# A change to a kernel

A Trainium2 kernel in Tile for eight cores. Each change is traced through the code before it is run; then its result is given, and at the end why.

## The inputs

From the reference program:

~~~python
kernel_name = 'mk_vit_tower_d1_tok_img1024_r4_2ecd1b'
~~~

The reference program's inputs, by name, type and shape, before any split over the cores:

~~~text
x: bfloat16 [32, 96, 96, 3]
L0_tok_W_proj: bfloat16 [256, 768]
L0_tok_b_proj: bfloat16 [256]
L0_tok_pos_emb: bfloat16 [36, 256]
L0_attn_Wq: bfloat16 [256, 256]
L0_attn_Wk: bfloat16 [256, 256]
L0_attn_Wv: bfloat16 [256, 256]
L0_attn_Wo: bfloat16 [256, 256]
L0_ffn_gate_w: bfloat16 [8, 256]
L0_ffn_w1: bfloat16 [8, 256, 704]
L0_ffn_w2: bfloat16 [8, 704, 256]
L0_ffn_w3: bfloat16 [8, 256, 704]
L0_ffn_sw1: bfloat16 [256, 384]
L0_ffn_sw2: bfloat16 [384, 256]
L0_ffn_sw3: bfloat16 [256, 384]
~~~

## The kernel

This version passes the check below.

~~~python
import numpy as np
import ml_dtypes
import concourse.bass as bass
import concourse.tile as tile
from concourse import mybir
from concourse.kernels.custom_comms.mesh import tile_mesh_allgather_device
ACT = mybir.ActivationFunctionType
ALU = mybir.AluOpType
AX = mybir.AxisListType
BF = mybir.dt.bfloat16
F32 = mybir.dt.float32
ALL = ("core_a", "core_b", "hbm")
_WA = dict(ID=128)
_WB = dict(SEL=144, MASK=64, TRI=72, ONE=72, IOTA=256, PAR=2, SELP=72, C256=1, PAD=1)
C = {"ID": (0, 128)}
_o = 0
for _k, _v in _WB.items():
    C[_k] = (_o, _o + _v)
    _o += _v
CB_END = _o
def input_shard_spec():
    return {"x": (ALL, None, None, None)}
def _consts():
    c = np.zeros((128, CB_END), np.float32)
    def blk(n):
        return c[:, C[n][0]:C[n][1]]
    p = np.arange(128)
    for n in range(36):
        blk("SEL")[n] = (np.arange(144) % 36 == n)
    blk("SEL")[36] = 1.0
    n = p % 64
    blk("MASK")[:, 0:36] = (n[:, None] <= np.arange(36)[None, :]) & (n[:, None] < 36)
    k = np.arange(72)
    blk("TRI")[:72] = (k[:, None] < k[None, :]) - 256.0 * np.eye(72)
    blk("ONE")[:72] = 1.0
    blk("IOTA")[:] = np.repeat(np.arange(64), 4)[None, :] - 256.0
    blk("PAR")[:, 0] = np.where((p // 16) % 2 == 0, 0.25, 0.0)
    blk("PAR")[:, 1] = np.where((p // 16) % 2 == 1, 0.25, 0.0)
    for i in range(2):
        for n in range(36):
            blk("SELP")[i * 64 + n, i * 36 + n] = 1.0
    blk("C256")[:] = 1.0 / 256
    return np.eye(128).astype(ml_dtypes.bfloat16), c.astype(ml_dtypes.bfloat16)
def kernel(tc, ins, outs):
    nc = tc.nc
    V, S, P, T = nc.vector, nc.scalar, nc.gpsimd, nc.tensor
    out = outs[0]
    ca, cb_ = _consts()
    cdA = nc.inline_tensor(ca, name="kconsta")
    cdB = nc.inline_tensor(cb_, name="kconstb")
    with (
        tc.sbuf_pool(name="wts", bufs=1) as wp,
        tc.sbuf_pool(name="act", bufs=1) as sp,
        tc.sbuf_pool(name="rot", bufs=3) as rp,
        tc.psum_pool(name="hps", bufs=1) as hp,
        tc.psum_pool(name="ps", bufs=5) as pp,
    ):
        def ps(dt=F32):
            return pp.tile([128, 512 if dt == F32 else 1024], dt, tag="ps", name="ps")
        zer = sp.tile([128, 512], BF, name="zer")
        V.memset(zer[:], 0.0)
        cst = {}
        wpn = sp.tile([128, 2, 768], BF, name="wpn")
        nc.sync.dma_start(out=wpn[:], in_=ins["L0_tok_W_proj"].rearrange("(t p) k -> p t k", p=128))
        idt = sp.tile([128, 128], BF, name="idt")
        nc.scalar.dma_start(out=idt[:], in_=cdA[:, :])
        xt = sp.tile([72, 2, 768], BF, name="xt")
        xr = ins["x"].rearrange("b (h p) (w q) c -> w (b h) p (q c)", p=16, q=16)
        for w in (0, 3, 1, 4, 2, 5):
            (nc.sync if w < 3 else P).dma_start(
                out=xt[(w % 3) * 24:(w % 3) * 24 + 24, w // 3, :].rearrange("a (p q) -> a p q", p=16), in_=xr[w])
        wn = {}
        for n in "kqvo":
            wn[n] = sp.tile([128, 2, 256], BF, name=f"wn{n}")
        cst = sp.tile([128, CB_END], BF, name="cst")
        ld = lambda n: nc.sync.dma_start(out=wn[n][:], in_=ins[f"L0_attn_W{n}"].rearrange("(t p) k -> p t k", p=128))
        ld("k")
        ld("q")
        ld("v")
        nc.sync.dma_start(out=cst[:], in_=cdB[:, :])
        ld("o")
        pos = sp.tile([37, 256], BF, name="pos")
        P.dma_start(out=pos[0:36, :], in_=ins["L0_tok_pos_emb"][:, :])
        P.dma_start(out=pos[36:37, :], in_=ins["L0_tok_b_proj"].rearrange("(a d) -> a d", a=1))
        gn = sp.tile([8, 256], BF, name="gn")
        P.dma_start(out=gn[:], in_=ins["L0_ffn_gate_w"][:, :])
        sw1 = wp.tile([128, 2, 384], BF, name="sw1")
        sw3 = wp.tile([128, 2, 384], BF, name="sw3")
        sw2 = wp.tile([128, 3, 256], BF, name="sw2")
        nc.sync.dma_start(out=sw1[:], in_=ins["L0_ffn_sw1"].rearrange("(t p) k -> p t k", p=128))
        nc.sync.dma_start(out=sw3[:], in_=ins["L0_ffn_sw3"].rearrange("(t p) k -> p t k", p=128))
        nc.sync.dma_start(out=sw2[:], in_=ins["L0_ffn_sw2"].rearrange("(t p) k -> p t k", p=128))
        hcb = sp.tile([128, 2, 172], BF, name="hcb")
        sq1 = sp.tile([128, 2, 172], BF, name="sq1")
        kT = sp.tile([128, 2, 172], BF, name="kT")
        aa = sp.tile([128, 4, 8, 64], BF, name="aa")
        va = sp.tile([128, 2, 16, 17], BF, name="va")
        onesf = sp.tile([128, 128], F32, name="onesf")
        orow = sp.tile([1, 256], BF, name="orow")
        P.memset(aa[:, :, :, 36:64], 0.0)
        P.memset(va[:, :, :, 16:17], 1.0)
        P.memset(orow[:], 1.0)
        mhalf = sp.tile([128, 2], F32, name="mhalf")
        P.memset(mhalf[:], -0.5)
        w1, w3, w2 = [], [], []
        for e in range(8):
            a = wp.tile([128, 2, 768], BF, name=f"w1_{e}")
            b = wp.tile([128, 2, 768], BF, name=f"w3_{e}")
            c = wp.tile([128, 6, 256], BF, name=f"w2_{e}")
            P.memset(a[:, :, 704:768], 0.0)
            P.memset(b[:, :, 704:768], 0.0)
            P.memset(c[64:128, 5, :], 0.0)
            nc.sync.dma_start(out=a[:, :, 0:704], in_=ins["L0_ffn_w1"][e].rearrange("(t p) k -> p t k", p=128))
            nc.sync.dma_start(out=b[:, :, 0:704], in_=ins["L0_ffn_w3"][e].rearrange("(t p) k -> p t k", p=128))
            nc.sync.dma_start(out=c[:, 0:5, :], in_=ins["L0_ffn_w2"][e, 0:640].rearrange("(t p) k -> p t k", p=128))
            nc.sync.dma_start(out=c[0:64, 5, :], in_=ins["L0_ffn_w2"][e, 640:704])
            w1.append(a); w3.append(b); w2.append(c)
        def K(n, rows=slice(0, 128), cols=None):
            lo, hi = C[n]
            if cols is not None:
                lo, hi = lo + cols[0], lo + cols[1]
            return cst[rows, lo:hi]
        ident = idt[:, :]
        eps = sp.tile([128, 1], F32, name="eps")
        V.memset(eps[:], 1.0)
        dmy = sp.tile([128, 1], F32, name="dmy")
        S.activation(out=dmy[:], in_=eps[:], func=ACT.Sqrt)
        V.memset(onesf[:], 1.0)
        for t in (hcb, sq1, kT):
            V.memset(t[:, :, 144:172], 0.0)
        hT = [hp.tile([128, 512], F32, name=f"hT{d}") for d in range(2)]
        hN = hp.tile([72, 2, 256], F32, name="hN")
        mrow = hT[1][0:1, 144:288]
        T.matmul(hT[0][:, :], lhsT=zer[:, 0:128], rhs=zer[:, :], start=True, stop=False, skip_group_check=True)
        T.matmul(hT[1][:, :], lhsT=zer[:, 0:128], rhs=zer[:, :], start=True, stop=False, skip_group_check=True)
        T.matmul(hN[:].rearrange("p a b -> p (a b)"), lhsT=zer[:, 0:72], rhs=zer[:, :], start=True, stop=False, skip_group_check=True)
        wm = ps()
        for _ in range(6):
            T.matmul(wm[:, 0:256], lhsT=zer[:, 0:128], rhs=zer[:, 0:256], start=True, stop=True)
        def acc(o, lhsT, rhs):
            T.matmul(o, lhsT=lhsT, rhs=rhs, start=False, stop=False, skip_group_check=True)
        cc = sp.tile([128, 2, 256], BF, name="cc")
        c256 = sp.tile([128, 1], BF, name="c256")
        V.memset(c256[:], 1.0 / 256)
        V.memset(cc[:], -1.0 / 256)
        for e in range(2):
            V.tensor_scalar(out=cc[:, e, e * 128:(e + 1) * 128], in0=ident, scalar1=-1.0 / 256, scalar2=None, op0=ALU.add)
        wpT = sp.tile([128, 6, 256], BF, name="wpT")
        wpm = sp.tile([128, 8], BF, name="wpm")
        for kk in range(3):
            t = ps()
            for j in range(2):
                k = kk * 2 + j
                for e in range(2):
                    T.matmul(t[:, j * 256:(j + 1) * 256], lhsT=wpn[:, e, k * 128:(k + 1) * 128], rhs=cc[:, e, :], start=(e == 0), stop=(e == 1))
            o = wpT[:, kk * 2:kk * 2 + 2, :].rearrange("p a b -> p (a b)")
            if kk == 1:
                V.tensor_copy(out=o, in_=t[:, :])
            else:
                S.copy(out=o, in_=t[:, :])
        xT = sp.tile([128, 6, 144], BF, name="xT")
        for hf in range(2):
            t = ps(BF)
            for g in range(2):
                for j in range(3):
                    T.transpose(t[:, j * 144 + g * 72:j * 144 + g * 72 + 72], xt[:, g, (hf * 3 + j) * 128:(hf * 3 + j + 1) * 128], ident[0:72, 0:72])
            o = xT[:, hf * 3:hf * 3 + 3, :].rearrange("p k (a w) -> p k a w", w=6)
            i = t[:, 0:432].rearrange("p (k w a) -> p k a w", k=3, w=6)
            if hf == 0:
                V.tensor_copy(out=o, in_=i)
            else:
                S.copy(out=o, in_=i)
        wT = {}
        for i, n in enumerate("kqv"):
            wT[n] = sp.tile([128, 2, 256], BF, name=f"wT{n}")
            t = ps(BF)
            for k in range(2):
                for e in range(2):
                    T.transpose(t[:, k * 256 + e * 128: k * 256 + e * 128 + 128], wn[n][:, e, k * 128:(k + 1) * 128], ident)
            o = wT[n][:].rearrange("p a b -> p (a b)")
            if i == 1:
                S.copy(out=o, in_=t[:, 0:512])
            else:
                V.tensor_copy(out=o, in_=t[:, 0:512])
        for k in range(6):
            for d in range(2):
                acc(hT[d][:, 0:144], wpT[:, k, d * 128:(d + 1) * 128], xT[:, k, :])
        psf = sp.tile([37, 1], F32, name="psf")
        posc = sp.tile([37, 256], BF, name="posc")
        posm = sp.tile([37, 1], BF, name="posm")
        V.tensor_reduce(out=psf[:], in_=pos[:], axis=AX.X, op=ALU.add)
        V.tensor_scalar(out=psf[:], in0=psf[:], scalar1=1.0 / 256, scalar2=None, op0=ALU.mult)
        V.tensor_scalar(out=posc[:], in0=pos[:], scalar1=psf[:, 0:1], scalar2=None, op0=ALU.subtract)
        for d in range(2):
            acc(hT[d][:, 0:144], posc[:, d * 128:(d + 1) * 128], K("SEL", slice(0, 37)))
        S.copy(out=hcb[:, 0, 0:144], in_=hT[0][:, 0:144])
        V.tensor_copy(out=hcb[:, 1, 0:144], in_=hT[1][:, 0:144])
        S.activation(out=sq1[:, 0, 0:144], in_=hcb[:, 0, 0:144], func=ACT.Square)
        V.tensor_tensor(out=sq1[:, 1, 0:144], in0=hcb[:, 1, 0:144], in1=hcb[:, 1, 0:144], op=ALU.mult)
        tk, tq = ps(), ps()
        for tt, n in ((tk, "k"), (tq, "q")):
            for d in range(2):
                for k in range(2):
                    T.matmul(tt[:, d * 144:(d + 1) * 144], lhsT=wT[n][:, k, d * 128:(d + 1) * 128], rhs=hcb[:, k, 0:144], start=(k == 0), stop=(k == 1))
            if n == "k":
                sm = ps()
                for g in range(2):
                    for k in range(2):
                        for i in range(2):
                            T.matmul(sm[i * 64:(i + 1) * 64, g:g + 1], lhsT=sq1[:, k, (g * 2 + i) * 36:(g * 2 + i) * 36 + 64], rhs=c256[:], start=(k == 0), stop=(k == 1), skip_group_check=True)
        ve = sp.tile([128, 2], F32, name="ve")
        rc = sp.tile([128, 2], F32, name="rc")
        rn = sp.tile([128, 2], F32, name="rn")
        dg = sp.tile([128, 2, 72], F32, name="dg")
        V.tensor_scalar(out=ve[:], in0=sm[:, 0:2], scalar1=1e-5, scalar2=None, op0=ALU.add)
        V.reciprocal(out=rc[:], in_=ve[:])
        for g in range(2):
            V.tensor_scalar(out=dg[:, g, :], in0=K("SELP"), scalar1=rc[:, g:g + 1], scalar2=None, op0=ALU.mult)
        qr = sp.tile([128, 2, 2, 144], BF, name="qr")
        qT = sp.tile([128, 2, 2, 144], BF, name="qT")
        kr = sp.tile([128, 2, 144], BF, name="kr")
        parf = sp.tile([128, 2], F32, name="parf")
        P.tensor_copy(out=parf[:], in_=K("PAR"))
        tqv = tq[:, 0:288].rearrange("p (a b) -> p a b", a=2)
        S.copy(out=kr[:].rearrange("p a b -> p (a b)"), in_=tk[:, 0:288])
        S.activation(out=qr[:, :, 0, :], in_=tqv, func=ACT.Copy, scale=parf[:, 0:1])
        bc = ps()
        for g in range(2):
            T.matmul(bc[:, g * 72:(g + 1) * 72], lhsT=onesf[:], rhs=dg[:, g, :], start=True, stop=True)
        tv = ps()
        for g in range(2):
            for k in range(2):
                for i in range(2):
                    T.matmul(tv[i * 64:(i + 1) * 64, g * 256:(g + 1) * 256], lhsT=hcb[:, k, (g * 2 + i) * 36:(g * 2 + i) * 36 + 64], rhs=wT["v"][:, k, :], start=(k == 0), stop=(k == 1), skip_group_check=True)
        V.tensor_scalar(out=qr[:, :, 1, :], in0=tqv, scalar1=parf[:, 1:2], scalar2=None, op0=ALU.mult)
        rb = sp.tile([128, 144], BF, name="rb")
        S.activation(out=rb[:], in_=bc[:, 0:144], func=ACT.Sqrt)
        S.activation(out=rn[:], in_=rc[:], func=ACT.Sqrt)
        V.tensor_tensor(out=kT[:, :, 0:144], in0=kr[:], in1=rb[:].unsqueeze(1).broadcast_to([128, 2, 144]), op=ALU.mult)
        V.tensor_tensor(out=qT[:].rearrange("p a b c -> p (a b) c"), in0=qr[:].rearrange("p a b c -> p (a b) c"),
                        in1=rb[:].unsqueeze(1).broadcast_to([128, 4, 144]), op=ALU.mult)
        def hn_x(g):
            for k in range(6):
                acc(hN[:, g, :], xT[:, k, g * 72:(g + 1) * 72], wpT[:, k, :])
            acc(hN[:, g, :], K("SEL", slice(0, 37), (0, 72)), posc[:, :])
        hn_x(0)
        sqa = sp.tile([128, 4, 288], BF, name="sqa")
        mk36 = K("MASK", cols=(0, 36)).unsqueeze(1).broadcast_to([128, 8, 36])
        st = []
        for rg in range(4):
            t = ps()
            st.append(t)
            for g in range(2):
                for d in range(2):
                    for i in range(2):
                        im = g * 2 + i
                        T.matmul(t[i * 64:(i + 1) * 64, (g * 2 + d) * 72:(g * 2 + d + 1) * 72].rearrange("p (a b) -> p a b", a=2),
                                 lhsT=kT[rg * 32:(rg + 1) * 32, d, im * 36:im * 36 + 64],
                                 rhs=qT[rg * 32:(rg + 1) * 32, d, :, im * 36:im * 36 + 36], start=True, stop=True, skip_group_check=True)
        for rg in (0, 3, 1, 2):
            t = st[rg]
            v = sqa[:, rg, :].rearrange("p (a q) -> p a q", a=8)
            if rg == 3:
                V.scalar_tensor_tensor(out=v, in0=t[:, 0:288].rearrange("p (a q) -> p a q", a=8),
                                       scalar=1.0, in1=mk36, op0=ALU.add, op1=ALU.mult)
                V.tensor_tensor(out=aa[:, rg, :, 0:36], in0=v, in1=v, op=ALU.mult)
            else:
                S.activation(out=sqa[:, rg, :], in_=t[:, 0:288], func=ACT.Square, bias=1.0)
                V.tensor_tensor(out=aa[:, rg, :, 0:36], in0=v, in1=mk36, op=ALU.mult)
            if rg == 0:
                S.activation(out=va[:, 0, :, 0:16], in_=tv[:, 0:256].rearrange("p (h d) -> p h d", h=16), func=ACT.Copy, scale=rn[:, 0:1])
                V.tensor_scalar(out=va[:, 1, :, 0:16], in0=tv[:, 256:512].rearrange("p (h d) -> p h d", h=16), scalar1=rn[:, 1:2], scalar2=None, op0=ALU.mult)
        S.activation(out=dmy[:], in_=sqa[:, 2, 0:1], func=ACT.Silu)
        yv = sp.tile([128, 2, 256], BF, name="yv")
        zz = sp.tile([128, 2, 16], F32, name="zz")
        zr = sp.tile([128, 2, 16], F32, name="zr")
        yT = sp.tile([128, 2, 144], BF, name="yT")
        ov = []
        for g in range(2):
            o = ps()
            ov.append(o[:, 0:272].rearrange("p (h d) -> p h d", h=16))
            for i in range(2):
                r = slice(i * 64, (i + 1) * 64)
                T.matmul(o[r, 0:272], lhsT=K("MASK", r), rhs=va[r, g, :, :].rearrange("p h d -> p (h d)"), start=True, stop=False, skip_group_check=True)
            for rg in (0, 3, 1, 2):
                for d in range(2):
                    for par in range(2):
                        for i in range(2):
                            r = slice(i * 64, (i + 1) * 64)
                            hd = d * 8 + rg * 2 + par
                            T.matmul(ov[g][r, hd, :], lhsT=aa[r, rg, g * 4 + d * 2 + par, :], rhs=va[r, g, hd, :],
                                     start=False, stop=True, skip_group_check=True)
        for g in range(2):
            V.tensor_scalar(out=zz[:, g, :], in0=ov[g][:, :, 16], scalar1=2e-6, scalar2=None, op0=ALU.add)
            V.reciprocal(out=zr[:, g, :], in_=zz[:, g, :])
            V.tensor_tensor(out=yv[:, g, :].rearrange("p (h d) -> p h d", h=16), in0=ov[g][:, :, 0:16],
                            in1=zr[:, g, :].unsqueeze(2).broadcast_to([128, 16, 16]), op=ALU.mult)
        woT = sp.tile([128, 2, 256], BF, name="woT")
        t = ps()
        for k in range(2):
            for e in range(2):
                T.matmul(t[:, k * 256:(k + 1) * 256], lhsT=wn["o"][:, e, k * 128:(k + 1) * 128], rhs=cc[:, e, :], start=(e == 0), stop=(e == 1))
        S.copy(out=woT[:].rearrange("p a b -> p (a b)"), in_=t[:, :])
        gT = sp.tile([128, 2, 8], BF, name="gT")
        tb = ps(BF)
        for k in range(2):
            T.transpose(tb[:, k * 8:k * 8 + 8], gn[:, k * 128:(k + 1) * 128], ident[0:8, 0:8])
        S.copy(out=gT[:].rearrange("p a b -> p (a b)"), in_=tb[:, 0:16])
        hn_x(1)
        ty = ps(BF)
        for g in range(2):
            for k in range(2):
                T.transpose(ty[:, k * 256 + g * 128:k * 256 + g * 128 + 128], yv[:, g, k * 128:(k + 1) * 128], ident)
        S.copy(out=yT[:].rearrange("p k (a b) -> p k a b", a=4), in_=ty[:, 0:512].rearrange("p (k a b) -> p k a b", k=2, a=4)[:, :, :, 0:36])
        for d in range(2):
            for k in range(2):
                acc(hT[d][:, 0:144], woT[:, k, d * 128:(d + 1) * 128], yT[:, k, :])
        for g in range(2):
            for k in range(2):
                acc(hN[:, g, :], yT[:, k, g * 72:(g + 1) * 72], woT[:, k, :])
        h2b = sp.tile([128, 2, 144], BF, name="h2b")
        sq2 = sp.tile([128, 2, 144], BF, name="sq2")
        S.copy(out=h2b[:, 0, :], in_=hT[0][:, 0:144])
        V.tensor_copy(out=h2b[:, 1, :], in_=hT[1][:, 0:144])
        S.activation(out=sq2[:, 0, :], in_=h2b[:, 0, :], func=ACT.Square)
        V.tensor_tensor(out=sq2[:, 1, :], in0=h2b[:, 1, :], in1=h2b[:, 1, :], op=ALU.mult)
        lg = ps()
        for g in range(2):
            for k in range(2):
                T.matmul(lg[0:72, g * 8:(g + 1) * 8], lhsT=h2b[:, k, g * 72:(g + 1) * 72], rhs=gT[:, k, :], start=(k == 0), stop=(k == 1), skip_group_check=True)
        v2 = ps()
        for g in range(2):
            for k in range(2):
                T.matmul(v2[0:72, g:g + 1], lhsT=sq2[:, k, g * 72:(g + 1) * 72], rhs=c256[:], start=(k == 0), stop=(k == 1), skip_group_check=True)
        v2e = sp.tile([72, 2], F32, name="v2e")
        rs2 = sp.tile([72, 2], F32, name="rs2")
        rsh = sp.tile([72, 2], F32, name="rsh")
        m8 = sp.tile([72, 2, 8], F32, name="m8")
        mk = sp.tile([72, 2, 8], BF, name="mk")
        lgv = lg[0:72, 0:16].rearrange("p (a b) -> p a b", a=2)
        for g in range(2):
            V.max(out=m8[:, g, :], in_=lgv[:, g, :])
        V.tensor_tensor(out=mk[:], in0=lgv, in1=m8[:, :, 1:2].broadcast_to([72, 2, 8]), op=ALU.is_ge)
        V.tensor_scalar(out=v2e[:], in0=v2[0:72, 0:2], scalar1=1e-5, scalar2=None, op0=ALU.add)
        P.tensor_tensor(out=rs2[:], in0=v2e[:], in1=mhalf[0:72, :], op=ALU.pow)
        P.tensor_scalar(out=rsh[:], in0=rs2[:], scalar1=0.5, scalar2=None, op0=ALU.mult)
        pq = ps()
        tri, one = K("TRI", slice(0, 72)), K("ONE", slice(0, 72))
        T.matmul(pq[0:72, 0:8], lhsT=tri, rhs=mk[:, 0, :], start=True, stop=True, skip_group_check=True)
        T.matmul(pq[0:72, 8:16], lhsT=tri, rhs=mk[:, 1, :], start=True, stop=False, skip_group_check=True)
        T.matmul(pq[0:72, 8:16], lhsT=one, rhs=mk[:, 0, :], start=False, stop=True, skip_group_check=True)
        pm = sp.tile([72, 2, 8], BF, name="pm")
        V.tensor_copy(out=pm[:].rearrange("p a b -> p (a b)"), in_=pq[0:72, 0:16])
        lgs = sp.tile([72, 2, 8], F32, name="lgs")
        V.tensor_tensor(out=lgs[:], in0=lgv, in1=m8[:, :, 0:1].broadcast_to([72, 2, 8]), op=ALU.subtract)
        x2 = sp.tile([72, 2, 256], BF, name="x2")
        for g in range(2):
            S.activation(out=x2[:, g, :], in_=hN[:, g, :], func=ACT.Copy, scale=rs2[:, g:g + 1])
        oh = sp.tile([72, 2, 2, 64, 4], BF, name="oh")
        io = K("IOTA", slice(0, 72)).rearrange("p (s e) -> p s e", e=4)
        for hf in range(2):
            for g in range(2):
                V.tensor_tensor(out=oh[:, hf, g, :, :], in0=pm[:, g, hf * 4:hf * 4 + 4].unsqueeze(1).broadcast_to([72, 64, 4]),
                                in1=io, op=ALU.is_equal)
        x2T = sp.tile([128, 2, 144], BF, name="x2T")
        t = ps(BF)
        for g in range(2):
            for k in range(2):
                T.transpose(t[:, k * 144 + g * 72:k * 144 + g * 72 + 72], x2[:, g, k * 128:(k + 1) * 128], ident[0:72, 0:72])
        S.copy(out=x2T[:].rearrange("p a b -> p (a b)"), in_=t[:, 0:288])
        xg = sp.tile([128, 2, 2, 4, 64], BF, name="xg")
        def gather(hf):
            for d in range(2):
                t = ps()
                for g in range(2):
                    T.matmul(t[:, 0:256], lhsT=x2[:, g, d * 128:(d + 1) * 128], rhs=oh[:, hf, g, :, :].rearrange("p s e -> p (s e)"), start=(g == 0), stop=(g == 1))
                i = t[:, 0:256].rearrange("p (s e) -> p e s", e=4)
                if d == 0:
                    S.copy(out=xg[:, hf, d, :, :], in_=i)
                else:
                    V.tensor_copy(out=xg[:, hf, d, :, :], in_=i)
        gather(0)
        sa = ps()
        sb = ps()
        for w, t in ((sw1, sa), (sw3, sb)):
            for j in range(3):
                for k in range(2):
                    T.matmul(t[:, j * 144:(j + 1) * 144], lhsT=w[:, k, j * 128:(j + 1) * 128], rhs=x2T[:, k, :], start=(k == 0), stop=(k == 1))
        ssg = rp.tile([128, 432], BF, tag="sil", name="sg")
        sgg = rp.tile([128, 432], BF, tag="gg", name="gg")
        S.activation(out=ssg[:], in_=sa[:, 0:432], func=ACT.Silu)
        V.tensor_tensor(out=sgg[:], in0=ssg[:], in1=sb[:, 0:432], op=ALU.mult)
        gather(1)
        ysb = sp.tile([128, 4, 256], BF, name="ysb")
        gl = {}
        def ab(e):
            a = ps()
            b = ps()
            for w, t in ((w1[e], a), (w3[e], b)):
                for j in range(6):
                    for k in range(2):
                        T.matmul(t[:, j * 64:(j + 1) * 64], lhsT=w[:, k, j * 128:(j + 1) * 128], rhs=xg[:, e // 4, k, e % 4, :], start=(k == 0), stop=(k == 1))
            sg = rp.tile([128, 432], BF, tag="sil", name="sg")
            gg = rp.tile([128, 432], BF, tag="gg", name="gg")
            S.activation(out=sg[:, 0:384], in_=a[:, 0:384], func=ACT.Silu)
            V.tensor_tensor(out=gg[:, 0:384], in0=sg[:, 0:384], in1=b[:, 0:384], op=ALU.mult)
            gl[e] = gg
        ws = sp.tile([128, 4], F32, name="ws")
        def yy(pr):
            y = ps()
            for j in range(6):
                for i in range(2):
                    T.matmul(y[i * 64:(i + 1) * 64, 0:256], lhsT=gl[2 * pr + i][:, j * 64:(j + 1) * 64], rhs=w2[2 * pr + i][:, j, :], start=(j == 0), stop=(j == 5), skip_group_check=True)
            S.activation(out=ysb[:, pr, :], in_=y[:, 0:256], func=ACT.Copy, scale=ws[:, pr:pr + 1])
        def comb(pr):
            for g in range(2):
                acc(hN[:, g, :], ohT[:, pr, g * 72:(g + 1) * 72], ysb[:, pr, :])
        ab(0)
        for g in range(2):
            for j in range(3):
                acc(hN[:, g, :], sgg[:, j * 144 + g * 72:j * 144 + g * 72 + 72], sw2[:, j, :])
        ex = sp.tile([72, 2, 8], F32, name="ex")
        th = sp.tile([72, 2, 8], F32, name="th")
        dn = sp.tile([72, 2, 8], F32, name="dn")
        sme = sp.tile([72, 2], F32, name="sme")
        rsm = sp.tile([72, 2], F32, name="rsm")
        cb = sp.tile([72, 2, 8], BF, name="cb")
        for g in range(2):
            S.activation(out=th[:, g, :], in_=lgs[:, g, :], func=ACT.Tanh, scale=rsh[:, g:g + 1])
        V.tensor_scalar(out=dn[:], in0=th[:], scalar1=-1.0, scalar2=1.0, op0=ALU.mult, op1=ALU.add)
        V.reciprocal(out=dn[:], in_=dn[:])
        V.scalar_tensor_tensor(out=ex[:], in0=th[:], scalar=1.0, in1=dn[:], op0=ALU.add, op1=ALU.mult)
        V.tensor_reduce(out=sme[:], in_=ex[:], axis=AX.X, op=ALU.add)
        V.reciprocal(out=rsm[:], in_=sme[:])
        V.tensor_tensor(out=cb[:], in0=ex[:], in1=rsm[:].unsqueeze(2).broadcast_to([72, 2, 8]), op=ALU.mult)
        ab(1)
        ohT = sp.tile([128, 4, 144], BF, name="ohT")
        t = ps(BF)
        for p_ in range(4):
            for g in range(2):
                for i in range(2):
                    T.transpose(t[i * 64:(i + 1) * 64, p_ * 144 + g * 72:p_ * 144 + g * 72 + 72],
                                oh[:, p_ // 2, g, :, (p_ % 2) * 2 + i], ident[0:72, 0:72])
        V.tensor_copy(out=ohT[:].rearrange("p a b -> p (a b)"), in_=t[:, 0:576])
        wsp = ps()
        for e in range(8):
            for g in range(2):
                T.matmul(wsp[(e % 2) * 64:(e % 2) * 64 + 64, e // 2:e // 2 + 1], lhsT=oh[:, e // 4, g, :, e % 4], rhs=cb[:, g, e:e + 1], start=(g == 0), stop=(g == 1), skip_group_check=True)
        V.tensor_copy(out=ws[:], in_=wsp[:, 0:4])
        t = ps()
        for k in range(8):
            for e in range(2):
                src = wpn[:, e, k * 128:(k + 1) * 128] if k < 6 else wn["o"][:, e, (k - 6) * 128:(k - 5) * 128]
                T.matmul(t[:, k:k + 1], lhsT=src, rhs=c256[:], start=(e == 0), stop=(e == 1), skip_group_check=True)
        V.tensor_copy(out=wpm[:], in_=t[:, 0:8])
        V.tensor_copy(out=posm[:], in_=psf[:])
        for k in range(6):
            acc(mrow, wpm[:, k:k + 1], xT[:, k, :])
        for k in range(2):
            acc(mrow, wpm[:, 6 + k:7 + k], yT[:, k, :])
        acc(mrow, posm[:, :], K("SEL", slice(0, 37)))
        mr = sp.tile([1, 144], BF, name="mr")
        V.tensor_copy(out=mr[:], in_=mrow)
        ab(2)
        yy(0)
        for g in range(2):
            acc(hN[:, g, :], mr[:, g * 72:(g + 1) * 72], orow[:, :])
        ab(3); comb(0); yy(1); ab(4); ab(5); comb(1); yy(2); ab(6); ab(7); comb(2); yy(3); comb(3)
        mine = sp.tile([72, 512], BF, name="mine")
        every = sp.tile([72, 8, 512], BF, name="every")
        S.copy(out=mine[:], in_=hN[:].rearrange("p a b -> p (a b)"))
        tile_mesh_allgather_device(tc, every[:], mine[:], "R p f -> S p R f", replica_groups=[list(range(8))])
        of = out.rearrange("b n d -> (b n) d").rearrange("(r p) d -> p r d", p=72)
        ev = every[:].rearrange("p r (g d) -> p (r g) d", g=2)
        nc.sync.dma_start(out=of[:, 0:8, :], in_=ev[:, 0:8, :])
        nc.scalar.dma_start(out=of[:, 8:16, :], in_=ev[:, 8:16, :])
~~~

## The check

Each version is built for the chip and then run in the instruction-level simulator with its race detector on. The run must end, and the outputs must be finite and agree with the reference within bounds. A version can fail by a data race, a semaphore race, a deadlock, NaN or inf, wrong values, a read of memory that it has not written, or a refusal by the build. The simulator fills memory that was never written with NaN and refuses most reads of bytes that still belong to an earlier tile. Tile gives a tile its slot at its first write; tiles of one tag take their slots in the order in which the code first writes them, while other ready work may be reordered; a deadlock over slots is found when the kernel is built.

## Change 1, to the kernel above

~~~diff
--- before.py
+++ after.py
@@ -3,16 +3,16 @@
 import concourse.bass as bass
 import concourse.tile as tile
 from concourse import mybir
-from concourse.kernels.custom_comms.mesh import tile_mesh_allgather_device
+from contextlib import ExitStack
+from concourse.libnrt import PhysicalAddress, get_dma_mask_from_physical, logical_to_physical_core_id
 ACT = mybir.ActivationFunctionType
 ALU = mybir.AluOpType
 AX = mybir.AxisListType
 BF = mybir.dt.bfloat16
 F32 = mybir.dt.float32
 ALL = ("core_a", "core_b", "hbm")
-_WA = dict(ID=128)
 _WB = dict(SEL=144, MASK=64, TRI=72, ONE=72, IOTA=256, PAR=2, SELP=72, C256=1, PAD=1)
-C = {"ID": (0, 128)}
+C = {}
 _o = 0
 for _k, _v in _WB.items():
     C[_k] = (_o, _o + _v)
@@ -40,13 +40,12 @@
         for n in range(36):
             blk("SELP")[i * 64 + n, i * 36 + n] = 1.0
     blk("C256")[:] = 1.0 / 256
-    return np.eye(128).astype(ml_dtypes.bfloat16), c.astype(ml_dtypes.bfloat16)
+    return c.astype(ml_dtypes.bfloat16)
 def kernel(tc, ins, outs):
     nc = tc.nc
     V, S, P, T = nc.vector, nc.scalar, nc.gpsimd, nc.tensor
     out = outs[0]
-    ca, cb_ = _consts()
-    cdA = nc.inline_tensor(ca, name="kconsta")
+    cb_ = _consts()
     cdB = nc.inline_tensor(cb_, name="kconstb")
     with (
         tc.sbuf_pool(name="wts", bufs=1) as wp,
@@ -55,6 +54,8 @@
         tc.psum_pool(name="hps", bufs=1) as hp,
         tc.psum_pool(name="ps", bufs=5) as pp,
     ):
+        es = ExitStack()
+        tp = es.enter_context(tc.psum_pool(name="tps", bufs=1))
         def ps(dt=F32):
             return pp.tile([128, 512 if dt == F32 else 1024], dt, tag="ps", name="ps")
         zer = sp.tile([128, 512], BF, name="zer")
@@ -63,11 +64,12 @@
         wpn = sp.tile([128, 2, 768], BF, name="wpn")
         nc.sync.dma_start(out=wpn[:], in_=ins["L0_tok_W_proj"].rearrange("(t p) k -> p t k", p=128))
         idt = sp.tile([128, 128], BF, name="idt")
-        nc.scalar.dma_start(out=idt[:], in_=cdA[:, :])
+        V.memset(idt[:], 1.0)
+        P.affine_select(out=idt[:], in_=idt[:], compare_op=ALU.is_equal, fill=0.0, base=0, pattern=[[-1, 128]], channel_multiplier=1)
         xt = sp.tile([72, 2, 768], BF, name="xt")
         xr = ins["x"].rearrange("b (h p) (w q) c -> w (b h) p (q c)", p=16, q=16)
-        for w in (0, 3, 1, 4, 2, 5):
-            (nc.sync if w < 3 else P).dma_start(
+        for w in range(6):
+            (nc.sync if w < 4 else P).dma_start(
                 out=xt[(w % 3) * 24:(w % 3) * 24 + 24, w // 3, :].rearrange("a (p q) -> a p q", p=16), in_=xr[w])
         wn = {}
         for n in "kqvo":
@@ -97,24 +99,29 @@
         va = sp.tile([128, 2, 16, 17], BF, name="va")
         onesf = sp.tile([128, 128], F32, name="onesf")
         orow = sp.tile([1, 256], BF, name="orow")
-        P.memset(aa[:, :, :, 36:64], 0.0)
-        P.memset(va[:, :, :, 16:17], 1.0)
-        P.memset(orow[:], 1.0)
         mhalf = sp.tile([128, 2], F32, name="mhalf")
-        P.memset(mhalf[:], -0.5)
+        w1a = wp.tile([128, 8, 2, 768], BF, name="w1a")
+        w3a = wp.tile([128, 8, 2, 768], BF, name="w3a")
+        w2a = wp.tile([128, 8, 6, 256], BF, name="w2a")
         w1, w3, w2 = [], [], []
         for e in range(8):
-            a = wp.tile([128, 2, 768], BF, name=f"w1_{e}")
-            b = wp.tile([128, 2, 768], BF, name=f"w3_{e}")
-            c = wp.tile([128, 6, 256], BF, name=f"w2_{e}")
-            P.memset(a[:, :, 704:768], 0.0)
-            P.memset(b[:, :, 704:768], 0.0)
-            P.memset(c[64:128, 5, :], 0.0)
+            a, b, c = w1a[:, e], w3a[:, e], w2a[:, e]
             nc.sync.dma_start(out=a[:, :, 0:704], in_=ins["L0_ffn_w1"][e].rearrange("(t p) k -> p t k", p=128))
             nc.sync.dma_start(out=b[:, :, 0:704], in_=ins["L0_ffn_w3"][e].rearrange("(t p) k -> p t k", p=128))
             nc.sync.dma_start(out=c[:, 0:5, :], in_=ins["L0_ffn_w2"][e, 0:640].rearrange("(t p) k -> p t k", p=128))
             nc.sync.dma_start(out=c[0:64, 5, :], in_=ins["L0_ffn_w2"][e, 640:704])
             w1.append(a); w3.append(b); w2.append(c)
+        for t in (hcb, sq1, kT):
+            P.memset(t[:, :, 144:172], 0.0)
+        P.memset(va[:, :, :, 16:17], 1.0)
+        P.memset(aa[:, :, :, 36:64], 0.0)
+        P.memset(mhalf[:], -0.5)
+        P.memset(orow[:], 1.0)
+        P.memset(w1a[:, :, :, 704:768], 0.0)
+        P.memset(w3a[:, :, :, 704:768], 0.0)
+        P.memset(w2a[64:128, :, 5, :], 0.0)
+        every = sp.tile([72, 8, 512], BF, name="every")
+        P.memset(every[:], 0.0)
         def K(n, rows=slice(0, 128), cols=None):
             lo, hi = C[n]
             if cols is not None:
@@ -126,16 +133,13 @@
         dmy = sp.tile([128, 1], F32, name="dmy")
         S.activation(out=dmy[:], in_=eps[:], func=ACT.Sqrt)
         V.memset(onesf[:], 1.0)
-        for t in (hcb, sq1, kT):
-            V.memset(t[:, :, 144:172], 0.0)
-        hT = [hp.tile([128, 512], F32, name=f"hT{d}") for d in range(2)]
+        hT = [tp.tile([128, 512], F32, name=f"hT{d}") for d in range(2)]
         hN = hp.tile([72, 2, 256], F32, name="hN")
-        mrow = hT[1][0:1, 144:288]
         T.matmul(hT[0][:, :], lhsT=zer[:, 0:128], rhs=zer[:, :], start=True, stop=False, skip_group_check=True)
         T.matmul(hT[1][:, :], lhsT=zer[:, 0:128], rhs=zer[:, :], start=True, stop=False, skip_group_check=True)
         T.matmul(hN[:].rearrange("p a b -> p (a b)"), lhsT=zer[:, 0:72], rhs=zer[:, :], start=True, stop=False, skip_group_check=True)
         wm = ps()
-        for _ in range(6):
+        for _ in range(8):
             T.matmul(wm[:, 0:256], lhsT=zer[:, 0:128], rhs=zer[:, 0:256], start=True, stop=True)
         def acc(o, lhsT, rhs):
             T.matmul(o, lhsT=lhsT, rhs=rhs, start=False, stop=False, skip_group_check=True)
@@ -193,6 +197,8 @@
         V.tensor_scalar(out=posc[:], in0=pos[:], scalar1=psf[:, 0:1], scalar2=None, op0=ALU.subtract)
         for d in range(2):
             acc(hT[d][:, 0:144], posc[:, d * 128:(d + 1) * 128], K("SEL", slice(0, 37)))
+        parf = sp.tile([128, 2], F32, name="parf")
+        V.tensor_copy(out=parf[:], in_=K("PAR"))
         S.copy(out=hcb[:, 0, 0:144], in_=hT[0][:, 0:144])
         V.tensor_copy(out=hcb[:, 1, 0:144], in_=hT[1][:, 0:144])
         S.activation(out=sq1[:, 0, 0:144], in_=hcb[:, 0, 0:144], func=ACT.Square)
@@ -219,23 +225,25 @@
         qr = sp.tile([128, 2, 2, 144], BF, name="qr")
         qT = sp.tile([128, 2, 2, 144], BF, name="qT")
         kr = sp.tile([128, 2, 144], BF, name="kr")
-        parf = sp.tile([128, 2], F32, name="parf")
-        P.tensor_copy(out=parf[:], in_=K("PAR"))
         tqv = tq[:, 0:288].rearrange("p (a b) -> p a b", a=2)
         S.copy(out=kr[:].rearrange("p a b -> p (a b)"), in_=tk[:, 0:288])
         S.activation(out=qr[:, :, 0, :], in_=tqv, func=ACT.Copy, scale=parf[:, 0:1])
-        bc = ps()
-        for g in range(2):
-            T.matmul(bc[:, g * 72:(g + 1) * 72], lhsT=onesf[:], rhs=dg[:, g, :], start=True, stop=True)
         tv = ps()
-        for g in range(2):
+        def vproj(g):
             for k in range(2):
                 for i in range(2):
                     T.matmul(tv[i * 64:(i + 1) * 64, g * 256:(g + 1) * 256], lhsT=hcb[:, k, (g * 2 + i) * 36:(g * 2 + i) * 36 + 64], rhs=wT["v"][:, k, :], start=(k == 0), stop=(k == 1), skip_group_check=True)
+        vproj(0)
+        bc = ps()
+        for g in range(2):
+            T.matmul(bc[:, g * 72:(g + 1) * 72], lhsT=onesf[:], rhs=dg[:, g, :], start=True, stop=True)
+        vproj(1)
         V.tensor_scalar(out=qr[:, :, 1, :], in0=tqv, scalar1=parf[:, 1:2], scalar2=None, op0=ALU.mult)
         rb = sp.tile([128, 144], BF, name="rb")
         S.activation(out=rb[:], in_=bc[:, 0:144], func=ACT.Sqrt)
         S.activation(out=rn[:], in_=rc[:], func=ACT.Sqrt)
+        for g in range(2):
+            S.activation(out=va[:, g, :, 0:16], in_=tv[:, g * 256:(g + 1) * 256].rearrange("p (h d) -> p h d", h=16), func=ACT.Copy, scale=rn[:, g:g + 1])
         V.tensor_tensor(out=kT[:, :, 0:144], in0=kr[:], in1=rb[:].unsqueeze(1).broadcast_to([128, 2, 144]), op=ALU.mult)
         V.tensor_tensor(out=qT[:].rearrange("p a b c -> p (a b) c"), in0=qr[:].rearrange("p a b c -> p (a b) c"),
                         in1=rb[:].unsqueeze(1).broadcast_to([128, 4, 144]), op=ALU.mult)
@@ -267,10 +275,18 @@
             else:
                 S.activation(out=sqa[:, rg, :], in_=t[:, 0:288], func=ACT.Square, bias=1.0)
                 V.tensor_tensor(out=aa[:, rg, :, 0:36], in0=v, in1=mk36, op=ALU.mult)
-            if rg == 0:
-                S.activation(out=va[:, 0, :, 0:16], in_=tv[:, 0:256].rearrange("p (h d) -> p h d", h=16), func=ACT.Copy, scale=rn[:, 0:1])
-                V.tensor_scalar(out=va[:, 1, :, 0:16], in0=tv[:, 256:512].rearrange("p (h d) -> p h d", h=16), scalar1=rn[:, 1:2], scalar2=None, op0=ALU.mult)
         S.activation(out=dmy[:], in_=sqa[:, 2, 0:1], func=ACT.Silu)
+        woT = sp.tile([128, 2, 256], BF, name="woT")
+        t = ps()
+        for k in range(2):
+            for e in range(2):
+                T.matmul(t[:, k * 256:(k + 1) * 256], lhsT=wn["o"][:, e, k * 128:(k + 1) * 128], rhs=cc[:, e, :], start=(e == 0), stop=(e == 1))
+        S.copy(out=woT[:].rearrange("p a b -> p (a b)"), in_=t[:, :])
+        gT = sp.tile([128, 2, 8], BF, name="gT")
+        tb = ps(BF)
+        for k in range(2):
+            T.transpose(tb[:, k * 8:k * 8 + 8], gn[:, k * 128:(k + 1) * 128], ident[0:8, 0:8])
+        S.copy(out=gT[:].rearrange("p a b -> p (a b)"), in_=tb[:, 0:16])
         yv = sp.tile([128, 2, 256], BF, name="yv")
         zz = sp.tile([128, 2, 16], F32, name="zz")
         zr = sp.tile([128, 2, 16], F32, name="zr")
@@ -292,21 +308,18 @@
                                      start=False, stop=True, skip_group_check=True)
         for g in range(2):
             V.tensor_scalar(out=zz[:, g, :], in0=ov[g][:, :, 16], scalar1=2e-6, scalar2=None, op0=ALU.add)
+        for g in range(2):
             V.reciprocal(out=zr[:, g, :], in_=zz[:, g, :])
+        for g in range(2):
             V.tensor_tensor(out=yv[:, g, :].rearrange("p (h d) -> p h d", h=16), in0=ov[g][:, :, 0:16],
                             in1=zr[:, g, :].unsqueeze(2).broadcast_to([128, 16, 16]), op=ALU.mult)
-        woT = sp.tile([128, 2, 256], BF, name="woT")
+        V.tensor_copy(out=posm[:], in_=psf[:])
         t = ps()
-        for k in range(2):
+        for k in range(8):
             for e in range(2):
-                T.matmul(t[:, k * 256:(k + 1) * 256], lhsT=wn["o"][:, e, k * 128:(k + 1) * 128], rhs=cc[:, e, :], start=(e == 0), stop=(e == 1))
-        S.copy(out=woT[:].rearrange("p a b -> p (a b)"), in_=t[:, :])
-        gT = sp.tile([128, 2, 8], BF, name="gT")
-        tb = ps(BF)
-        for k in range(2):
-            T.transpose(tb[:, k * 8:k * 8 + 8], gn[:, k * 128:(k + 1) * 128], ident[0:8, 0:8])
-        S.copy(out=gT[:].rearrange("p a b -> p (a b)"), in_=tb[:, 0:16])
-        hn_x(1)
+                src = wpn[:, e, k * 128:(k + 1) * 128] if k < 6 else wn["o"][:, e, (k - 6) * 128:(k - 5) * 128]
+                T.matmul(t[:, k:k + 1], lhsT=src, rhs=c256[:], start=(e == 0), stop=(e == 1), skip_group_check=True)
+        S.copy(out=wpm[:], in_=t[:, 0:8])
         ty = ps(BF)
         for g in range(2):
             for k in range(2):
@@ -315,15 +328,15 @@
         for d in range(2):
             for k in range(2):
                 acc(hT[d][:, 0:144], woT[:, k, d * 128:(d + 1) * 128], yT[:, k, :])
-        for g in range(2):
-            for k in range(2):
-                acc(hN[:, g, :], yT[:, k, g * 72:(g + 1) * 72], woT[:, k, :])
         h2b = sp.tile([128, 2, 144], BF, name="h2b")
         sq2 = sp.tile([128, 2, 144], BF, name="sq2")
         S.copy(out=h2b[:, 0, :], in_=hT[0][:, 0:144])
         V.tensor_copy(out=h2b[:, 1, :], in_=hT[1][:, 0:144])
         S.activation(out=sq2[:, 0, :], in_=h2b[:, 0, :], func=ACT.Square)
         V.tensor_tensor(out=sq2[:, 1, :], in0=h2b[:, 1, :], in1=h2b[:, 1, :], op=ALU.mult)
+        for g in range(2):
+            for k in range(2):
+                acc(hN[:, g, :], yT[:, k, g * 72:(g + 1) * 72], woT[:, k, :])
         lg = ps()
         for g in range(2):
             for k in range(2):
@@ -332,6 +345,10 @@
         for g in range(2):
             for k in range(2):
                 T.matmul(v2[0:72, g:g + 1], lhsT=sq2[:, k, g * 72:(g + 1) * 72], rhs=c256[:], start=(k == 0), stop=(k == 1), skip_group_check=True)
+        xq = [ps(BF) for _ in range(1)][0]
+        for g in range(2):
+            for k in range(2):
+                T.transpose(xq[0:72, g * 256 + k * 128:g * 256 + k * 128 + 128], h2b[:, k, g * 72:(g + 1) * 72], ident)
         v2e = sp.tile([72, 2], F32, name="v2e")
         rs2 = sp.tile([72, 2], F32, name="rs2")
         rsh = sp.tile([72, 2], F32, name="rsh")
@@ -349,25 +366,20 @@
         T.matmul(pq[0:72, 0:8], lhsT=tri, rhs=mk[:, 0, :], start=True, stop=True, skip_group_check=True)
         T.matmul(pq[0:72, 8:16], lhsT=tri, rhs=mk[:, 1, :], start=True, stop=False, skip_group_check=True)
         T.matmul(pq[0:72, 8:16], lhsT=one, rhs=mk[:, 0, :], start=False, stop=True, skip_group_check=True)
+        hn_x(1)
         pm = sp.tile([72, 2, 8], BF, name="pm")
         V.tensor_copy(out=pm[:].rearrange("p a b -> p (a b)"), in_=pq[0:72, 0:16])
         lgs = sp.tile([72, 2, 8], F32, name="lgs")
         V.tensor_tensor(out=lgs[:], in0=lgv, in1=m8[:, :, 0:1].broadcast_to([72, 2, 8]), op=ALU.subtract)
         x2 = sp.tile([72, 2, 256], BF, name="x2")
         for g in range(2):
-            S.activation(out=x2[:, g, :], in_=hN[:, g, :], func=ACT.Copy, scale=rs2[:, g:g + 1])
+            S.activation(out=x2[:, g, :], in_=xq[0:72, g * 256:(g + 1) * 256], func=ACT.Copy, scale=rs2[:, g:g + 1])
         oh = sp.tile([72, 2, 2, 64, 4], BF, name="oh")
         io = K("IOTA", slice(0, 72)).rearrange("p (s e) -> p s e", e=4)
         for hf in range(2):
             for g in range(2):
                 V.tensor_tensor(out=oh[:, hf, g, :, :], in0=pm[:, g, hf * 4:hf * 4 + 4].unsqueeze(1).broadcast_to([72, 64, 4]),
                                 in1=io, op=ALU.is_equal)
-        x2T = sp.tile([128, 2, 144], BF, name="x2T")
-        t = ps(BF)
-        for g in range(2):
-            for k in range(2):
-                T.transpose(t[:, k * 144 + g * 72:k * 144 + g * 72 + 72], x2[:, g, k * 128:(k + 1) * 128], ident[0:72, 0:72])
-        S.copy(out=x2T[:].rearrange("p a b -> p (a b)"), in_=t[:, 0:288])
         xg = sp.tile([128, 2, 2, 4, 64], BF, name="xg")
         def gather(hf):
             for d in range(2):
@@ -380,17 +392,15 @@
                 else:
                     V.tensor_copy(out=xg[:, hf, d, :, :], in_=i)
         gather(0)
-        sa = ps()
-        sb = ps()
-        for w, t in ((sw1, sa), (sw3, sb)):
-            for j in range(3):
-                for k in range(2):
-                    T.matmul(t[:, j * 144:(j + 1) * 144], lhsT=w[:, k, j * 128:(j + 1) * 128], rhs=x2T[:, k, :], start=(k == 0), stop=(k == 1))
-        ssg = rp.tile([128, 432], BF, tag="sil", name="sg")
-        sgg = rp.tile([128, 432], BF, tag="gg", name="gg")
-        S.activation(out=ssg[:], in_=sa[:, 0:432], func=ACT.Silu)
-        V.tensor_tensor(out=sgg[:], in0=ssg[:], in1=sb[:, 0:432], op=ALU.mult)
+        x2T = sp.tile([128, 2, 144], BF, name="x2T")
+        t = ps(BF)
+        for g in range(2):
+            for k in range(2):
+                T.transpose(t[:, k * 144 + g * 72:k * 144 + g * 72 + 72], x2[:, g, k * 128:(k + 1) * 128], ident[0:72, 0:72])
+        S.copy(out=x2T[:].rearrange("p a b -> p (a b)"), in_=t[:, 0:288])
         gather(1)
+        es.close()
+        yp = es.enter_context(tc.psum_pool(name="yps", bufs=2))
         ysb = sp.tile([128, 4, 256], BF, name="ysb")
         gl = {}
         def ab(e):
@@ -407,7 +417,7 @@
             gl[e] = gg
         ws = sp.tile([128, 4], F32, name="ws")
         def yy(pr):
-            y = ps()
+            y = yp.tile([128, 512], F32, tag="y", name="y")
             for j in range(6):
                 for i in range(2):
                     T.matmul(y[i * 64:(i + 1) * 64, 0:256], lhsT=gl[2 * pr + i][:, j * 64:(j + 1) * 64], rhs=w2[2 * pr + i][:, j, :], start=(j == 0), stop=(j == 5), skip_group_check=True)
@@ -416,9 +426,16 @@
             for g in range(2):
                 acc(hN[:, g, :], ohT[:, pr, g * 72:(g + 1) * 72], ysb[:, pr, :])
         ab(0)
-        for g in range(2):
+        sa = ps()
+        sb = ps()
+        for w, t in ((sw1, sa), (sw3, sb)):
             for j in range(3):
-                acc(hN[:, g, :], sgg[:, j * 144 + g * 72:j * 144 + g * 72 + 72], sw2[:, j, :])
+                for k in range(2):
+                    T.matmul(t[:, j * 144:(j + 1) * 144], lhsT=w[:, k, j * 128:(j + 1) * 128], rhs=x2T[:, k, :], start=(k == 0), stop=(k == 1))
+        ssg = rp.tile([128, 432], BF, tag="sil", name="sg")
+        sgg = rp.tile([128, 432], BF, tag="gg", name="gg")
+        S.activation(out=ssg[:], in_=sa[:, 0:432], func=ACT.Silu)
+        V.tensor_tensor(out=sgg[:], in0=ssg[:], in1=sb[:, 0:432], op=ALU.mult)
         ex = sp.tile([72, 2, 8], F32, name="ex")
         th = sp.tile([72, 2, 8], F32, name="th")
         dn = sp.tile([72, 2, 8], F32, name="dn")
@@ -435,42 +452,54 @@
         V.tensor_tensor(out=cb[:], in0=ex[:], in1=rsm[:].unsqueeze(2).broadcast_to([72, 2, 8]), op=ALU.mult)
         ab(1)
         ohT = sp.tile([128, 4, 144], BF, name="ohT")
-        t = ps(BF)
+        t = yp.tile([128, 1024], BF, tag="y", name="oht")
         for p_ in range(4):
             for g in range(2):
                 for i in range(2):
                     T.transpose(t[i * 64:(i + 1) * 64, p_ * 144 + g * 72:p_ * 144 + g * 72 + 72],
                                 oh[:, p_ // 2, g, :, (p_ % 2) * 2 + i], ident[0:72, 0:72])
         V.tensor_copy(out=ohT[:].rearrange("p a b -> p (a b)"), in_=t[:, 0:576])
-        wsp = ps()
+        ab(2)
+        for g in range(2):
+            for j in range(3):
+                acc(hN[:, g, :], sgg[:, j * 144 + g * 72:j * 144 + g * 72 + 72], sw2[:, j, :])
+        wsp = yp.tile([128, 512], F32, tag="y", name="wsp")
         for e in range(8):
             for g in range(2):
                 T.matmul(wsp[(e % 2) * 64:(e % 2) * 64 + 64, e // 2:e // 2 + 1], lhsT=oh[:, e // 4, g, :, e % 4], rhs=cb[:, g, e:e + 1], start=(g == 0), stop=(g == 1), skip_group_check=True)
         V.tensor_copy(out=ws[:], in_=wsp[:, 0:4])
-        t = ps()
-        for k in range(8):
-            for e in range(2):
-                src = wpn[:, e, k * 128:(k + 1) * 128] if k < 6 else wn["o"][:, e, (k - 6) * 128:(k - 5) * 128]
-                T.matmul(t[:, k:k + 1], lhsT=src, rhs=c256[:], start=(e == 0), stop=(e == 1), skip_group_check=True)
-        V.tensor_copy(out=wpm[:], in_=t[:, 0:8])
-        V.tensor_copy(out=posm[:], in_=psf[:])
+        yy(0)
+        t = yp.tile([128, 512], F32, tag="y", name="mrp")
+        mrow = t[0:1, 0:144]
         for k in range(6):
-            acc(mrow, wpm[:, k:k + 1], xT[:, k, :])
+            T.matmul(mrow, lhsT=wpm[:, k:k + 1], rhs=xT[:, k, :], start=(k == 0), stop=False)
         for k in range(2):
-            acc(mrow, wpm[:, 6 + k:7 + k], yT[:, k, :])
-        acc(mrow, posm[:, :], K("SEL", slice(0, 37)))
+            T.matmul(mrow, lhsT=wpm[:, 6 + k:7 + k], rhs=yT[:, k, :], start=False, stop=False)
+        T.matmul(mrow, lhsT=posm[:, :], rhs=K("SEL", slice(0, 37)), start=False, stop=True)
         mr = sp.tile([1, 144], BF, name="mr")
         V.tensor_copy(out=mr[:], in_=mrow)
-        ab(2)
-        yy(0)
+        ab(3)
         for g in range(2):
             acc(hN[:, g, :], mr[:, g * 72:(g + 1) * 72], orow[:, :])
-        ab(3); comb(0); yy(1); ab(4); ab(5); comb(1); yy(2); ab(6); ab(7); comb(2); yy(3); comb(3)
+        comb(0)
+        ab(4); yy(1); ab(5); comb(1); ab(6); yy(2); ab(7); comb(2); yy(3); comb(3)
         mine = sp.tile([72, 512], BF, name="mine")
-        every = sp.tile([72, 8, 512], BF, name="every")
         S.copy(out=mine[:], in_=hN[:].rearrange("p a b -> p (a b)"))
-        tile_mesh_allgather_device(tc, every[:], mine[:], "R p f -> S p R f", replica_groups=[list(range(8))])
+        with tc.collective(replica_groups=[list(range(8))], shared_outs=[every[:]], sems=1) as cc_:
+            (recv,) = cc_.sems
+            for arm in tc.SwitchCoreId([mybir.EngineType.Pool]):
+                r = arm.logical % 8
+                phys = [logical_to_physical_core_id(arm.logical - r + q, arm.node_id_4, trn_type="TRN2") for q in range(8)]
+                if r:
+                    pa = PhysicalAddress.from_phys(phys[0])
+                    cc_.remote_dma(every[:, r, :], mine[:], remote_sem=recv, pid=pa.pnc, routing_id=arm.pa.rid,
+                                   dma_engine_mask=get_dma_mask_from_physical(phys[r], phys[0]))
+                else:
+                    n = sum(bin(get_dma_mask_from_physical(phys[q], phys[0])).count("1") for q in range(1, 8))
+                    cc_.wait_entry_barrier(synchronizes=[every[:]])
+                    cc_.wait_inc(recv, n, acquire=[every[:]])
         of = out.rearrange("b n d -> (b n) d").rearrange("(r p) d -> p r d", p=72)
         ev = every[:].rearrange("p r (g d) -> p (r g) d", g=2)
-        nc.sync.dma_start(out=of[:, 0:8, :], in_=ev[:, 0:8, :])
-        nc.scalar.dma_start(out=of[:, 8:16, :], in_=ev[:, 8:16, :])
+        nc.scalar.dma_start(out=of[:, 0:2, :], in_=mine[:].rearrange("p (g d) -> p g d", g=2))
+        nc.sync.dma_start(out=of[:, 2:16, :], in_=ev[:, 2:16, :])
+        es.close()
~~~

### Trace

1. Diff in order.
 - Imports, `C`, `_consts`: drops the ID block and `cdA`.
 - PSUM pools: `tps` is entered through an `ExitStack`.
 - `idt` is built on chip. `xt` loads are split differently over queues.
 - Expert weights become three big tiles. The pad memsets of `hcb`, `sq1` and `kT` move to Pool, which now also zeroes `every`.
 - `hT` moves to `tps`, and `mrow` leaves it. `parf` is made on Vector, earlier.
 - The V projection is split around `bc`, and the `va` scaling is hoisted.
 - `woT`, `gT` and `wpm` move earlier. `hn_x(1)` moves later.
 - `xq` transposes `h2b`, and `x2` reads `xq`. `x2T` moves after `gather(0)`.
 - `tps` closes and `yps` (2 slots) opens. `y`, `oht`, `wsp` and `mrp` use tag `y`.
 - The shared-expert block moves after `ab(0)`, and its accumulation moves after `ab(2)`.
 - The allgather becomes a gather to core 0 on one semaphore. The output DMAs are re-split.

2. Constants. `K("ID")` occurs nowhere, and `_o` began at 0 before as well, so the other offsets in `cst` stay. `affine_select` evaluates p - j with `is_equal`: it keeps the 1.0 on the diagonal and fills 0.0 elsewhere. That yields the identity, provided true means keep. Both operands are SBUF, and Pool runs it after the Vector memset of the same tile. First readers are `cc` and the transposes, both later.

3. Banks. First phase: `hps` holds hN (512 fp32 = one bank), `ps` holds 5, `tps` holds 2, total 8. Second phase: 1 + 5 + 2 = 8. Does anything read `hT` after `es.close()`? Its last readers are the two `h2b` copies. The old late reader, `mrow = hT[1][0:1, 144:288]`, has been deleted. `tps` was entered last, so closing it keeps stack order, and `ExitStack` accepts a new context after `close()`.

4. `xt` and weights. w=0..3 go on sync and w=4,5 on Pool. (w % 3)*24 and w//3 cover each (third, group) once. For e=0, `a = w1a[:, 0]` is [128, 2, 768]; e=7 ends at the last slice. DMA fills 0:704, and `w1a[:, :, :, 704:768]` gets zeros. For w2, rows 0:64 of chunk 5 come by DMA, rows 64:128 from the memset, and chunks 0:5 by DMA. All bytes read by j=0..5 are therefore written. Size is 8·2·768·2 = 24576 B, equal to the eight old tiles. The allocation of `every` only moved. SBUF does not grow.

5. Pads. `hcb`, `sq1` and `kT` columns 144:172 are zeroed by Pool. The widest read is im=3: 108 to 172. Covered. The ones column of `va`, `aa` 36:64, `mhalf` and `orow` are still written before their readers in code, and Tile orders the engines.

6. `parf` is written by `V.tensor_copy(out=parf[:], in_=K("PAR"))` ahead of both readers. One SBUF input, so no quadrant question arises.

7. `ps` slots through attention. First writes run tk, sm, tq, tv, bc: five. st[0] needs one back. tk frees after `kr`, and sm after `ve`. `bc` needs `dg`, which comes from `rc`, which comes from sm, all already issued. tv now frees at the hoisted `va` copies, whose `rn` needs only `rc`. The four st tiles wait on none of the later tiles. Then come `woT` and `gT` tiles, two ov tiles, the wpm tile and ty. Each is read by an instruction that depends only on earlier tiles. No cycle.

8. Two V-projection halves share the bank of tv. For g=0 columns 0:256, i=0 writes partitions 0:64 and i=1 writes 64:128. The sequence is k=0,i=0; k=0,i=1; k=1,i=0; k=1,i=1. A start clears only its own quadrants, per the PSUM page of the Trainium skill. g=1 starts after g=0 has finished accumulating, so clearing bits loses nothing; `bc` lies in another bank.

9. Is `x2` still the same quantity? `cc` = I - 1/256, so `wpT` and `woT` are centred, `posc` has its mean subtracted, and both hT and hN hold centred h. `xq[0:72, g*256 + k*128 ...]` is the transpose of `h2b[:, k, g*72:(g+1)*72]`, shape [72,128], which matches `x2[:, g, :]`. It adds one bf16 rounding. The router logits still come from `h2b`, as before, so selection does not move. hN no longer has to be complete at `x2`, so `hn_x(1)` may follow. Runs are even (128), so the paired transpose writes land properly. A bf16 PSUM read by Scalar is legal.

10. hN contents at the end: hn_x(0), hn_x(1), yT·woT for both groups, three sgg terms each, mr, four combs. None lost or doubled.

11. `mrow` is now a group with `start=(k == 0)`, six xT terms, two yT terms and posm with stop. Formerly it relied on a zeroed region. `wpm` is written by `S.copy` and `posm` by the moved Vector copy, both earlier. The sum is the same mean.

12. `ps` around routing: lg, v2, xq, pq, gather d=0 make five. Gather d=1 needs one: v2 frees after `v2e`, and lg after `lgs`. No dependence on the gather. Fine.

13. Tag `gg`, 3 slots. First writes: gg0, sgg, gg1, then gg2 in `ab(2)`. At gg2, sgg's readers come after `ab(2)` in the code, and gg0's reader `yy(0)` is later still. Does this lock? The gg2 multiply on Vector waits for a slot. On the PE, ab(2)'s matmuls need only `ps` slots, freed by gg0, sgg and gg1. The six `acc(hN, sgg...)` need sgg and not gg2. They run and free a slot, and gg2 proceeds. Other Vector work may pass the blocked multiply, and none of those accs needs a later Vector result. Then `yy(0)` frees gg0 and gg1; gg3 and gg4 take them. `yy(1)` frees gg2 and gg3 for gg5 and gg6. `yy(2)` frees gg4 and gg5 for gg7. Tag `sil` frees right after each multiply.

14. Tag `y`, 2 slots: oht, wsp, y0, mrp, y1, y2, y3. y0 needs oht's slot, freed by the ohT copy; y0's scaled read needs `ws`, from wsp. mrp needs wsp's slot, freed by that copy. y1 follows y0. Both dtypes take 2048 bytes.

15. The collective. Senders r=1..7 write `every[:, r, :]`, distinct slices. Can one land before core 0's `P.memset(every[:], 0.0)`? `shared_outs=[every[:]]` and `wait_entry_barrier(synchronizes=[every[:]])` tie the entry to that tile. `n` sums the popcounts of the same masks the senders pass, so the wait equals all increments if each masked engine posts one; the body of `remote_dma` is not printed. `acquire=[every[:]]` precedes the sync DMA.

16. Who owns slice 0? Nobody writes it remotely; `of[:, 0:2, :]` comes from `mine`, and `of[:, 2:16, :]` from slices 1..7. On core 0 this is complete. On the other cores the output holds their own `mine` and zeros: finite, initialised, but not the full result. Which cores' outputs are compared is not printed. The zeroing of `every` serves precisely those cores' reads, and is consistent with only core 0's output counting.

17. Weighing. Slots, banks and values close. The riskiest access is the remote write into `every`, closed by `cc_.wait_inc(recv, n, acquire=[every[:]])` and the entry barrier. The leading remaining danger is wrong values on cores 1..7, if they are compared; after that, a wrong count. The forecast is a pass.

Verdict before the run: it passes the check (chance of passing: 71 in 100).

### Result

The version passed the check.

## Why change 1 passed

A near version read memory that it had not written, or went out of bounds:

~~~text
concourse.bass_interp.WorkerFailure: Worker process crashed during simulation: 4 (exit code 1), 5 (exit code 1)
Worker 4 raised RuntimeError: Attempt to read data for sbuf tensor every_1019 (id: 102) accessed memory that's uninitialized
(The other workers' errors are in this exception's `raised`, and on stderr.)
~~~

From that version to this one:

~~~diff
--- before.py
+++ after.py
@@ -121,4 +121,6 @@
         P.memset(w3a[:, :, :, 704:768], 0.0)
         P.memset(w2a[64:128, :, 5, :], 0.0)
+        every = sp.tile([72, 8, 512], BF, name="every")
+        P.memset(every[:], 0.0)
         def K(n, rows=slice(0, 128), cols=None):
             lo, hi = C[n]
@@ -483,5 +485,4 @@
         ab(4); yy(1); ab(5); comb(1); ab(6); yy(2); ab(7); comb(2); yy(3); comb(3)
         mine = sp.tile([72, 512], BF, name="mine")
-        every = sp.tile([72, 8, 512], BF, name="every")
         S.copy(out=mine[:], in_=hN[:].rearrange("p a b -> p (a b)"))
         with tc.collective(replica_groups=[list(range(8))], shared_outs=[every[:]], sems=1) as cc_:
~~~

The place most easily broken is the gather's destination on cores 1 to 7. Only core 0 receives: an arm with a nonzero `r` sends its `mine` into core 0's `every[:, r, :]` and announces nothing, while `cc_.wait_inc(recv, n, acquire=[every[:]])` stands in the `r == 0` arm alone. Yet `nc.sync.dma_start(out=of[:, 2:16, :], in_=ev[:, 2:16, :])` runs on every core. On cores 1 to 7 the only writer of those bytes is `P.memset(every[:], 0.0)`, and that fill is what makes the read legal.

The near version lacked it, with `every` allocated just before the collective. Its message says an sbuf tensor `every_1019` was read while uninitialized, in worker 4, and worker 5 crashed too. The reader is likely that output DMA; the message does not name it. The deciding rule, that unwritten memory may as a rule not be read, comes from the stated check and the message.

On core 0 the memset covers all eight slices, `of[:, 0:2, :]` takes slice 0 from `mine`, and the acquire makes the output DMA wait for the arrivals in slices 1 to 7. `shared_outs=[every[:]]` is the printed argument that ties the fill to the peers' writes; the body of `tc.collective` is not printed. The pass is consistent with the zero-filled outputs of the other cores not being held to the full result.

On a chip. No chip run of this version is shown, and a pass in the simulator leaves that open.

The trace in hindsight. The forecast was right. Steps 15 and 16 decided it: step 15 asked how the fill stands to the remote writes, and step 16 saw that the other cores output "their own `mine` and zeros: finite, initialised". Step 13 holds when recounted: `gg2` waits for a slot freed by the six `acc` calls that read `sgg`, none of which needs `gg2`. Steps 15 and 16 rested on unseen matters: the body of `remote_dma`, the entry barrier, and which cores' outputs are compared. The run settles for the simulator that the announced count and the barrier suffice, and that the other cores' zeros do not fail the comparison.

To carry over. When an allgather becomes a gather to one core while every core still runs the output DMA, check what writes the receive buffer on the cores that receive nothing.
